# A change to a kernel

A Trainium2 kernel in raw Bass. Each change is traced through the code before it is run; then its result is given, and at the end why.

## The inputs

From the reference program:

~~~python
kernel_name = 'mk_flamingo_gated_d1_seqx_r8_0db9f5'
~~~

The reference program's inputs, by name, type and shape:

~~~text
x: float32 [32, 64, 512]
ctx_4096: float32 [32, 64, 512]
g_xattn: float32 [1]
g_ffn: float32 [1]
L0_xattn_Wq: float32 [512, 4096]
L0_xattn_Wk: float32 [512, 512]
L0_xattn_Wv: float32 [512, 512]
L0_xattn_Wo: float32 [4096, 512]
L0_ffn_router_w: float32 [512, 16]
L0_ffn_router_b: float32 [16]
L0_ffn_router_bias: float32 [16]
L0_ffn_ew1: float32 [16, 512, 128]
L0_ffn_eb1: float32 [16, 128]
L0_ffn_ew2: float32 [16, 512, 128]
L0_ffn_eb2: float32 [16, 128]
L0_ffn_ew3: float32 [16, 128, 512]
L0_ffn_eb3: float32 [16, 512]
L0_ffn_sw1: float32 [512, 256]
L0_ffn_sb1: float32 [256]
L0_ffn_sw2: float32 [512, 256]
L0_ffn_sb2: float32 [256]
L0_ffn_sw3: float32 [256, 512]
L0_ffn_sb3: float32 [512]
~~~

## The kernel

This version passes the check below. Parts that the changes do not touch are left out, as marked.

~~~python
from contextlib import ExitStack
import numpy as np
import concourse.bass as bass
import concourse.mybir as mybir
from concourse.alu_op_type import AluOpType as ALU
ACT = mybir.ActivationFunctionType
AX = mybir.AxisListType
F32 = mybir.dt.float32
F32R = mybir.dt.float32r
P = 128
BATCH = 32
SQ = 64
SC = 64
D = 512
C = D // P
# ... lines 16 to 18 left out
T = BATCH * SQ
TILES = T // P
OCTETS = T // 512
# ... lines 22 to 24 left out
E = 16
# ... lines 26 to 33 left out
    def sb(self, name, shape, dt=F32):
        return self.stack.enter_context(self.nc.sbuf_tensor(name, shape, dt))
# ... lines 36 to 49 left out
def stage_one(nc, a, common, scratch):
# ... lines 51 to 53 left out
    common["stats3"] = kept.enter_context(nc.sbuf_tensor("stats3", [P, TILES, 6], F32))
    common["mean_var3"] = kept.enter_context(nc.sbuf_tensor("mean_var3", [P, TILES, 2], F32))
    common["shared_bias"] = kept.enter_context(nc.sbuf_tensor("shared_bias", [P, 2, 2], F32))
# ... lines 57 to 61 left out
    w_raw = [h.sb(f"w_raw{i}", [P, 1024]) for i in range(2)]
# ... lines 63 to 65 left out
    wq0 = [h.sb(f"wq_{part}0", [P, C, 256], F32R) for part in ("hi", "lo")]
    common.update(w_raw=w_raw, xt0=xt0, wq0=wq0, raw_in=[s.sem(f"raw_in{i}") for i in range(2)],
# ... lines 68 to 70 left out
    def first_piece(buf):
        return buf[:].rearrange("p (c n) -> p c n", c=C)
    with ExitStack() as stack:
        b = Buffers(nc, stack)
        ctx_raw = b.sb("ctx_raw", [P, 4, D])
        kv_raw = [w_raw[0][:], w_raw[1][:], wk_raw[:, 0], wk_raw[:, 1]]
        kv_raw = [part.rearrange("p (c n) -> p c n", c=2) for part in kv_raw]
        wk_hi = b.sb("wk_hi", [P, C, D], F32R)
        wk_lo = b.sb("wk_lo", [P, C, D], F32R)
        wv_hi = b.sb("wv_hi", [P, C, D], F32R)
        wv_lo = b.sb("wv_lo", [P, C, D], F32R)
# ... lines 82 to 85 left out
        normed = [b.sb(f"normed{i}", [P, D]) for i in range(2)]
# ... lines 87 to 96 left out
        x_in = [b.sem(f"x_in{i}") for i in range(OCTETS)]
# ... lines 98 to 126 left out
        def _(sp):
# ... lines 128 to 137 left out
            for o in range(1, OCTETS):
                sp.dma_start(y[:, 4 * o:4 * o + 4, :], x_v[o]).then_inc(x_in[o], 16)
            for o in range(OCTETS):
                for u in range(UNITS):
                    src, i = u % 2, u // 2
                    if u == 7 and o + 1 < OCTETS:
# ... lines 144 to 157 left out
                if o == 1:
                    sp.wait_ge(kv_lo_made, 4)
                    for i in range(2):
                        sp.dma_start(first_piece(w_raw[i]), wq_v[0, :, :, 256 * i:256 * i + 256]
# ... lines 162 to 168 left out
            for i in range(4):
                sp.wait_ge(k_stored[i], 16 * OCTETS)
                sp.wait_ge(v_stored[i], 16 * 4 * OCTETS)
            for i in range(2):
                sp.wait_ge(x_stored[i], 16 * 2 * OCTETS)
# ... lines 174 to 185 left out
        def _(act):
            def std_of(lo, hi):
                act.wait_ge(meanvar_made, hi)
                act.activation(std[:, lo:hi], mean_var[:, lo:hi, 1], ACT.Sqrt, bias=eps[:]).then_inc(std_made, 1)
            def split_hi(piece, hi):
                act.wait_ge(kv_in[piece], 16)
                act.activation(half_of(hi, piece), kv_raw[piece], ACT.Copy,
                               scale=(1.0, SCALE)[piece // 2]).then_inc(kv_hi_made, 1)
            def tok(o, u):
# ... lines 195 to 198 left out
                act.activation(tok_hi[o % 2][:, src, :, i * P:(i + 1) * P], ps_t[u % 2][:],
                               ACT.Copy).then_inc(tok_hi_made, 1)
            def v_copy(o, u):
# ... lines 202 to 205 left out
                act.activation(v_out[u % 4][:], ps_v[u % 2][:].rearrange("p (g d) -> p g d", g=NKV),
                               ACT.Copy).then_inc(v_copied, 1)
# ... lines 208 to 212 left out
            act.activation(ones_r[:], ones[:], ACT.Copy)
            for o in range(OCTETS):
# ... lines 215 to 225 left out
                if o + 1 < OCTETS:
                    tok(o + 1, 0)
                if o == 2:
                    act.wait_ge(common["raw_in"][0], 16)
                    act.activation(wq0[0][:], first_piece(w_raw[0]), ACT.Copy).then_inc(common["w_hi_made"], 1)
        @block.vector
        def _(dve):
            def stats_of(lo, hi):
                for n in range(lo, hi):
                    dve.bn_stats(stats[:, n, :], y[:, n, :]).then_inc(stats_made, 1)
                for n in range(lo, hi):
                    dve.wait_ge(stats_made, n + 1)
                    dve.bn_aggr(mean_var[:, n, :], stats[:, n, :]).then_inc(meanvar_made, 1)
            def rstd_of(lo, hi, count):
                dve.wait_ge(std_made, count)
                dve.reciprocal(rstd[:, lo:hi], std[:, lo:hi]).then_inc(rstd_made, 1)
                dve.wait_ge(rstd_made, count)
            def split_low(piece, lo, hi):
                dve.wait_ge(kv_hi_made, piece + 1)
                dve.scalar_tensor_tensor(out=half_of(lo, piece), in0=kv_raw[piece],
                                         scalar=(1.0, SCALE)[piece // 2], in1=f32(half_of(hi, piece)),
# ... lines 247 to 273 left out
            for o in range(OCTETS):
# ... lines 275 to 287 left out
                for job in range(UNITS):
                    k_copy(o, job)
                    if o + 1 < OCTETS and job in (0, 1):
                        normalise(4 * o + 4 + job)
                    if o + 1 < OCTETS and job == 4:
                        tok_low(o + 1, 0)
                if o == 2:
                    dve.wait_ge(common["w_hi_made"], 1)
                    dve.tensor_tensor(wq0[1][:], first_piece(w_raw[0]), f32(wq0[0][:]),
                                      ALU.subtract).then_inc(common["w_lo_made"], 1)
        @block.tensor
        def _(pe):
# ... lines 300 to 337 left out
            for o in range(OCTETS):
# ... lines 339 to 346 left out
                for job in range(UNITS):
                    if o + 1 < OCTETS and job == 5:
# ... lines 349 to 371 left out
        self.half = (j + 1) % 2
# ... lines 373 to 380 left out
class SecondNorm:
    ROUNDS = ((0, 9), (9, 12), (12, TILES))
    def __init__(self, b, common, signals, normed, x_hi, x_lo, rw, logits_t, roots, banks, fold, bias_copied):
# ... lines 384 to 387 left out
        self.ps_t = [bank[:].rearrange("p (c t) -> p c t", c=C) for bank in (banks[0], banks[1], banks[7])]
        self.ps_l, self.ps_turn = banks[2:4], banks[6]
# ... lines 390 to 407 left out
    def inverse_root(self, pool, k):
        lo, hi = self.ROUNDS[k]
        v, r, w = self.std[:, lo:hi], self.root[:, lo:hi], self.trial[:, lo:hi]
# ... lines 411 to 415 left out
        for i in range(3):
# ... lines 417 to 419 left out
            out = self.rstd[:, lo:hi] if i == 2 else r
# ... lines 421 to 424 left out
    def root_seed(self, dve, k):
        lo, hi = self.ROUNDS[k]
        v, r, w = self.std[:, lo:hi], self.root[:, lo:hi], self.trial[:, lo:hi]
# ... lines 428 to 432 left out
        then(dve.tensor_scalar(v, self.mean_var[:, lo:hi, 1], EPS, None, ALU.add))
# ... lines 434 to 441 left out
    def normalise(self, eng, n):
# ... lines 443 to 445 left out
        elif n == 2:
# ... lines 447 to 453 left out
    def turn(self, pe, n):
# ... lines 455 to 457 left out
        elif n == 0:
            pe.wait_ge(self.signals["q_lo_made"], 128)
        elif n == 2:
# ... lines 461 to 464 left out
    def x_high(self, act, n):
# ... lines 466 to 469 left out
        act.activation(self.x_hi[n // 4][:, :, tokens], self.ps_t[n % 3], ACT.Copy).then_inc(self.x_hi_made, 1)
# ... lines 471 to 475 left out
    def logits(self, pe, o, rw_made):
# ... lines 477 to 481 left out
        elif o >= 2:
# ... lines 483 to 488 left out
    def copy_logits(self, act, o):
# ... lines 490 to 492 left out
        act.activation(self.logits_t[o], self.ps_l[o % 2][0:2 * E, :], ACT.Copy).then_inc(self.logits_t_copied, 1)
# ... lines 494 to 499 left out
def stage_two(nc, a, common, scratch):
    y, ident, gain = common["y"], common["ident"], common["gain_attn"]
    keep = Buffers(nc, common["kept"])
    with ExitStack() as stack:
        b = Buffers(nc, stack)
        wq_hi, wq_lo = [[common["wq0"][k]] + [b.sb(f"wq_{part}{i}", [P, C, 256], F32R) for i in range(1, 4)]
                        for k, part in enumerate(("hi", "lo"))]
        wo_hi = b.sb("wo_hi", [P, HG, D], F32R)
        wo_lo = b.sb("wo_lo", [P, HG, D], F32R)
        w_raw = common["w_raw"]
# ... lines 510 to 515 left out
        kt.append(b.sb("kt1", [P, 2, QB, KEYS], F32R))
        vt.append(b.sb("vt1", [KEYS, QB, 2, DH], F32R))
        q_hi.append(b.sb("q_hi1", [P, QB, HG, SQ], F32R))
        q_lo.append(b.sb("q_lo1", [P, QB, HG, SQ], F32R))
# ... lines 520 to 564 left out
        def piece_raw(i):
            shape = dict(c=C) if i < 4 else dict(c=2)
            return w_raw[i % 2][:].rearrange("p (c n) -> p c n", **shape)
# ... lines 568 to 630 left out
        def scalar(act):
            front = common["front"]
            def split_piece(g, i):
# ... lines 634 to 639 left out
                act.activation(piece_of(wq_hi, wo_hi, i), piece_raw(i), ACT.Copy).then_inc(w_hi_made, 1)
            def query_hi(quad, quad_parity, p):
# ... lines 642 to 644 left out
                act.activation(by_heads(q_hi[quad_parity], p), ps_q[p % 2][:].rearrange("p (h b t) -> p h b t", h=2, b=QB),
                               ACT.Copy).then_inc(q_hi_made, 1)
            def keys_hi(quad, quad_parity):
# ... lines 648 to 650 left out
                act.activation(kt[quad_parity][:, 0], kt_raw[:], ACT.Copy).then_inc(k_hi_made, 1)
            def values_hi(quad, quad_parity):
# ... lines 653 to 655 left out
                act.activation(vt[quad_parity][:, :, 0], vt_raw[:], ACT.Copy).then_inc(v_hi_made, 1)
            def step(s, o, g):
                m, j = s.m, s.j
                if s.scores:
# ... lines 660 to 662 left out
                    act.activation(s_cross[:], ps_s[:, :, 1], ACT.Copy).then_inc(cross_copied, 1)
                if s.pv:
# ... lines 665 to 667 left out
                    act.activation(p_hi[:], ps_p[:].rearrange("k i t -> k (i t)"), ACT.Copy).then_inc(p_hi_made, 1)
# ... lines 669 to 674 left out
                if s.pv:
# ... lines 676 to 678 left out
                    act.activation(o_hi[s.last_parity][:, :, s.last_token], ps_o[:], ACT.Copy).then_inc(o_hi_made, 1)
# ... lines 680 to 700 left out
        def vector(dve):
# ... lines 702 to 729 left out
            def step(s, o, g):
# ... lines 731 to 770 left out
                if isinstance(s.t, int) and m in (120, 125):
                    lo, hi = front.ROUNDS[m // 125]
                    for tile in range(lo, hi):
# ... lines 774 to 884 left out
SLOT = 256
SLOTS = (2 * T + E * (SLOT - 1)) // SLOT
ROOM = -(-SLOTS // 2) * 2
class SharedExpert:
    JOBS = 2 * OCTETS
    DEEP = 4
    def __init__(self, b, up, down, x_hi, x_lo, silu, h_sb, h, ps_up, ps_down, y, bias, bias_copied, gates_copied,
                 stacked, b3):
        self.up, self.down, self.x_hi, self.x_lo = up, down, x_hi, x_lo
        self.silu, self.h_sb, self.h, self.ps_up, self.ps_down = silu, h_sb, h, ps_up, ps_down
        self.y, self.bias, self.bias_copied, self.gates_copied = y, bias, bias_copied, gates_copied
        self.stacked, self.b3 = stacked, b3
        self.raw_in = [b.sem(f"s_raw_in{half}") for half in range(2)]
        self.w_hi_made = b.sem("s_w_hi_made")
        self.w_lo_made = b.sem("s_w_lo_made")
        self.up_done = b.sem("s_up_done")
        self.gate_copied = b.sem("s_gate_copied")
        self.h_made = b.sem("s_h_made")
        self.h_hi_made = b.sem("s_h_hi_made")
        self.h_lo_made = b.sem("s_h_lo_made")
        self.down_done = b.sem("s_down_done")
        self.y_added = b.sem("s_y_added")
    def load(self, sp, a, half, raw):
        n = slice(INTER * half, INTER * half + INTER)
        for i, name in enumerate(("L0_ffn_sw1", "L0_ffn_sw2")):
            sp.dma_start(raw[:, i].rearrange("p (c n) -> p c n", c=C),
                         a[name][:, n].rearrange("(p c) n -> p c n", c=C)).then_inc(self.raw_in[half], 16)
        sp.dma_start(raw[:, 2], a["L0_ffn_sw3"][n, :]).then_inc(self.raw_in[half], 16)
    def split_high(self, act, half, raw):
        act.wait_ge(self.raw_in[half], 48)
        act.activation(self.up[half][0][:], raw[:, 0:2], ACT.Copy)
        act.activation(self.down[half][0][:], raw[:, 2], ACT.Copy).then_inc(self.w_hi_made, 1)
    def split_low(self, dve, half, raw):
        dve.wait_ge(self.w_hi_made, half + 1)
        dve.tensor_tensor(self.up[half][1][:], raw[:, 0:2], f32(self.up[half][0][:]), ALU.subtract)
# ... lines 920 to 926 stand in the diff
        if j == 0:
            act.wait_ge(self.bias_copied, 1)
        if j >= self.DEEP:
            act.wait_ge(self.h_lo_made, j - self.DEEP + 1)
        act.activation(self.silu[r][:], self.pair(j)[0][:], ACT.Silu, bias=self.bias[:, 0, half:half + 1])
        act.activation(self.h_sb[r][:], self.pair(j)[1][:], ACT.Identity,
# ... lines 933 to 939 stand in the diff
        dve.wait_ge(self.gate_copied, j + 1)
        dve.tensor_tensor(self.h_sb[r][:], self.silu[r][:], self.h_sb[r][:], ALU.mult).then_inc(self.h_made, 1)
    def dve_low(self, dve, j):
        h_hi, h_lo = self.h[j // 2][j % 2]
        dve.wait_ge(self.h_hi_made, j + 1)
        dve.tensor_tensor(h_lo[:], self.h_sb[j % self.DEEP][:], f32(h_hi[:]), ALU.subtract).then_inc(self.h_lo_made, 1)
    def dve_add(self, dve, n, gain):
        dve.wait_ge(self.down_done, n + 1)
        dve.scalar_tensor_tensor(out=self.y[:, n, :], in0=self.ps_down[n % 8][:], scalar=gain[:],
                                 in1=self.y[:, n, :], op0=ALU.mult, op1=ALU.add).then_inc(self.y_added, 1)
    def pe_up(self, pe, j, k, lo=0, hi=C):
        o, half = j // 2, j % 2
# ... lines 952 to 959 stand in the diff
        for c in range(lo, hi):
            n = slice(INTER * c, INTER * c + INTER)
            last = three_pass(pe, self.pair(j)[k][:], w_hi[:, k, n], w_lo[:, k, n], self.x_hi[o][:, c, :],
                              self.x_lo[o][:, c, :], c == 0, c == C - 1)
        if k == 1 and hi == C:
            last.then_inc(self.up_done, 1)
    def pe_down(self, pe, n):
        bank, tokens = self.ps_down[n % 8], slice(n % 4 * P, n % 4 * P + P)
        if n >= 8:
            pe.wait_ge(self.y_added, n - 7)
        for half in range(2):
            h_hi, h_lo = self.h[n // 4][half]
            three_pass(pe, bank[:], h_hi[:, tokens], h_lo[:, tokens], self.down[half][0][:], self.down[half][1][:],
                       half == 0, False)
        pe.matmul(bank[:], self.stacked[:, P * n:P * n + P], self.b3[:], start=False, stop=True
                  ).then_inc(self.down_done, 1)
def stage_three(nc, a, common, scratch, out):
    y, ident, gain, ones_r = common["y"], common["ident"], common["gain_ffn"], common["ones_r"]
    signals = common["signals"]
    xn = nc.dram_tensor("xn_table", (T, D), F32, kind="Internal").ap()
    COLS = 2 * SLOTS
    NOWHERE = 4 * T
    CONSTS = 22
    with ExitStack() as stack:
        b = Buffers(nc, stack)
        with ExitStack() as after_up:
# ... lines 986 to 997 stand in the diff
        x_hi, x_lo = x_parts[0::2], x_parts[1::2]
        moe = {
            "x_hi": x_hi,
            "x_lo": x_lo,
            "shared_bias": common["shared_bias"],
            "slot_bias": b.sb("slot_bias", [P, 2, ROOM]),
            "slot_expert": b.sb("slot_expert", [P, ROOM], mybir.dt.int32),
            "slot_token": b.sb("slot_token", [P, COLS], mybir.dt.uint32),
            "slot_row": b.sb("slot_row", [P, COLS], mybir.dt.uint32),
            "slot_gate": b.sb("slot_gate", [P, COLS]),
        }
        biases = [b.sb(f"biases{i}", [P, 2]) for i in range(2)]
        with ExitStack() as up_front:
            e = Buffers(nc, up_front)
            s_silu = [e.sb(f"s_silu{i}", [P, 512]) for i in range(SharedExpert.DEEP)]
            s_h_sb = [e.sb(f"s_h_sb{i}", [P, 512]) for i in range(SharedExpert.DEEP)]
        work = [[b.sb(f"{name}{i}", [P, 512], dt) for i in range(2)]
                for name, dt in (("silu", F32), ("h_sb", F32), ("h_hi", F32R), ("h_lo", F32R))]
        with ExitStack() as early:
            e = Buffers(nc, early)
            normed = [e.sb(f"normed3_{i}", [P, D]) for i in range(2, RING)]
        with ExitStack() as middle:
            e = Buffers(nc, middle)
            hot_row = [e.sb(f"hot_row{i}", [P, TILES // 2, P]) for i in range(2)]
            hot_col = [e.sb("hot_col0", [P, TILES // 2, 2, COLS])]
        y2_early = [b.sb(f"y2_early{i}", [P, 2, D])[:] for i in range(3)]
        with ExitStack() as up_front:
            e = Buffers(nc, up_front)
            sw_up = [[e.sb(f"sw_up_{part}0", [P, 2, 512], F32R) for part in ("hi", "lo")]]
        y_out = [b.sb(f"y_out{i}", [P, 2, D]) for i in range(2)]
        sw_down = [[b.sb(f"sw_down_{part}0", [P, 512], F32R) for part in ("hi", "lo")]]
        w_raw = [b.sb(f"w3_raw{i}", [P, 3, 512]) for i in range(2)]
        rows_in = [b.sb(f"rows_in{i}", [P, 2, D]) for i in range(2)]
        sw_raw = w_raw
        with ExitStack() as early:
            e = Buffers(nc, early)
            e.sb("apart4", [P, 41912 // 4])
            normed = [e.sb(f"normed3_{i}", [P, D]) for i in range(2)] + normed
            eps = e.sb("eps3", [P, 1])
            spare = e.sb("spare3", [P, 1])
            std = e.sb("std3", [P, TILES])
            rstd = e.sb("rstd3", [P, TILES])
            root = e.sb("root3", [P, TILES])
            trial = e.sb("trial3", [P, TILES])
            fold = e.sb("fold", [2 * E, E])
            rw_raw = e.sb("rw_raw", [P, C, E])
            rw = e.sb("rw", [P, C, 2, E], F32R)
            rb = e.sb("rb", [P, E])
# ... lines 1046 to 1048 left out
        with ExitStack() as behind:
            e = Buffers(nc, behind)
            e.sb("apart0", [P, 41912 // 4])
            sw_down.append([e.sb(f"sw_down_{part}1", [P, 512], F32R) for part in ("hi", "lo")])
        with ExitStack() as middle:
            e = Buffers(nc, middle)
            hot_col.append(e.sb("hot_col1", [P, TILES // 2, 2, COLS]))
# ... lines 1056 to 1084 left out
            before = e.sb("before", [P, E, E])
# ... lines 1086 to 1094 left out
            earlier_r = e.sb("earlier_r", [P, P], F32R)
            gates_t = [rows_in[1][0:2 * E, i] for i in range(2)]
            logits_t = [rows_in[i // 2][0:2 * E, i % 2] for i in range(4)]
            probs = logits
            chosen = [both[:, i] for i in range(2)]
            full = ties[:].rearrange("p n g h -> p (n g h)")[:, 0:E * (T // SLOT)].rearrange("p (e k) -> p e k", e=E)
            pairs = beats[:].rearrange("p n g h -> p n (g h)")
            ends = both[:].rearrange("p i n e -> p (i n e)").rearrange("p (r e) -> p r e", e=E)
            places = masked
            gates = e.sb("gates3", [P, TILES, 32])
        with ExitStack() as second_half:
            e = Buffers(nc, second_half)
            e.sb("apart7", [P, 7168])
            sw_up.append([e.sb(f"sw_up_{part}1", [P, 2, 512], F32R) for part in ("hi", "lo")])
            b3_raw = e.sb("b3_raw", [32, D])[:]
        with ExitStack() as last:
            e = Buffers(nc, last)
            y2_pairs = y2_early + [e.sb(f"y2_{k}", [P, 2, D])[:] for k in range(10)]
        y2_pairs += [buf[:, 0:2] for buf in (*rows_in, *w_raw)]
        y2 = [y2_pairs[2 * p:2 * p + 2] for p in range(TILES // 2)]
        xs_hi = [b.sb(f"xs_hi{i}", [P, C, SLOT], F32R) for i in range(2)]
        xs_lo = [b.sb(f"xs_lo{i}", [P, C, SLOT], F32R) for i in range(2)]
        w_parts = [[b.sb(f"w3_{part}{i}", [P, 3, 512], F32R) for part in ("hi", "lo")] for i in range(2)]
        w_hi, w_lo = zip(*w_parts)
        silu, h_sb, h_hi, h_lo = [[buf[:, 0:SLOT] for buf in pair] for pair in work]
        banks = [b.ps(f"bank{i}", [P, 512]) for i in range(8)]
        ps_t = [bank[:].rearrange("p (c t) -> p c t", c=C) for bank in banks[0:2]]
        ps_turn = banks[6]
        ps_rank = banks[2][:, 0:(TILES + 1) * E]
        ps_slots = banks[2][:, (TILES + 1) * E:(TILES + 1) * E + 2 * COLS]
        ps_bias = banks[3]
        ps_g = banks[6:8]
        ps_up = [bank[:].rearrange("p (k t) -> p k t", k=2) for bank in banks[2:4]]
        ps_down = banks[4:8]
# ... lines 1129 to 1135 stand in the diff
        consts_made = b.sem("consts3_made")
        common["front"] = front = SecondNorm(b, common, signals, normed, x_hi, x_lo, rw, logits_t,
                                             (rstd, std, root, trial, eps, spare), banks, fold, bias_copied)
        xn_stored, transposed, x_lo_made = front.xn_stored, front.transposed, front.x_lo_made
        logits_turned = front.logits_turned
        small_hi_made = b.sem("small_hi_made")
        small_lo_made = b.sem("small_lo_made")
        bias_turned = b.sem("bias_turned")
        routed = b.sem("routed")
        logits_made = b.sem("logits_made")
        exp_made = b.sem("exp3_made")
        mask_made = b.sem("mask_made")
        ranked = b.sem("ranked")
        experts_made = b.sem("experts_made")
        slot_bias_done = b.sem("slot_bias_done")
# ... lines 1151 to 1166 left out
        up_done = b.sem("up_done")
        silu_made = b.sem("silu_made")
        h_made = b.sem("h_made")
        h_hi_made = b.sem("h_hi_made")
        h_lo_made = b.sem("h_lo_made")
        down_done = b.sem("down_done")
        y_out_made = b.sem("y_out_made")
        y_scattered = [b.sem(f"y_scattered{i}") for i in range(2)]
        y2_in = [b.sem(f"y2_in{p}") for p in range(TILES // 2)]
        y_done = b.sem("y_done")
        y2_added = b.sem("y2_added")
        stored = b.sem("stored")
        line = lambda name: a[name].rearrange("(a b) -> a b", a=1)
        small = [(rw_raw[:], a["L0_ffn_router_w"].rearrange("(p c) e -> p c e", c=C)),
                 (rb[:], line("L0_ffn_router_b").to_broadcast([P, E])),
                 (rbias[:], line("L0_ffn_router_bias").to_broadcast([P, E])),
                 (shared_rows[0:2], a["L0_ffn_sb1"].rearrange("(s n) -> s n", s=2)),
                 (shared_rows[2:4], a["L0_ffn_sb2"].rearrange("(s n) -> s n", s=2)),
                 (bias_rows[0][:], a["L0_ffn_eb1"]),
                 (bias_rows[1][:], a["L0_ffn_eb2"])]
        SMALL = 16 * len(small)
        xn_v = xn.rearrange("(n p) d -> n p d", p=P)
        choices_y = scratch["slots_y"]
# ... lines 1190 to 1195 stand in the diff
            for s in range(4):
                slot(s, s % 2)
            with eng.Fori(2, LAST // 2 - 1) as k:
                slot(2 * k, 0)
                slot(2 * k + 1, 1)
            for s in range(LAST // 2 * 2 - 2, SLOTS):
                slot(s, s % 2)
        sync_two, scalar_two, vector_two, tensor_two = common["two"]
        def act_extra(act, m):
            if m == 124:
                act.wait_ge(small_in, SMALL)
                act.activation(rw[:, :, 0], rw_raw[:], ACT.Copy).then_inc(small_hi_made, 1)
            if m == 128:
                shared.split_high(act, 0, sw_raw[0])
                act.wait_ge(consts_made, 1)
# ... lines 1211 to 1213 left out
        def dve_extra(dve, m):
            if m == 124:
# ... lines 1216 to 1218 left out
                dve.tensor_copy(moe["shared_bias"][:].rearrange("p i s -> p (i s)"),
                                banks[7][:, 0:4]).then_inc(bias_copied, 1)
            if m == 130:
                shared.split_low(dve, 0, sw_raw[0])
        def pe_extra(pe, m):
            if m == 124:
                pe.wait_ge(small_in, SMALL)
                pe.transpose(banks[7][:, 0:4], shared_rows[:], ident[0:4, 0:4]).then_inc(bias_turned, 1)
# ... lines 1227 to 1231 left out
        def _(sp):
# ... lines 1233 to 1245 left out
            sp.wait_ge(consts_made, 5)
            sp.dma_start(b3_raw[0:E], a["L0_ffn_eb3"]).then_inc(b3_in, 16)
            sp.dma_start(b3_raw[E:E + 1], line("L0_ffn_sb3")).then_inc(b3_in, 16)
            def load_w(s, r):
                if late(s, 2):
                    sp.wait_ge(w_up_lo_made, s - 1)
                    sp.wait_ge(w_down_lo_made, s - 1)
                column = slice(s, s + 1) if isinstance(s, int) else bass.ds(s, 1)
                e = sp.value_load(moe["slot_expert"][0:1, column], min_val=0, max_val=E - 1)
                for i, name in enumerate(("L0_ffn_ew1", "L0_ffn_ew2")):
                    sp.dma_start(w_raw[r][:, i].rearrange("p (c n) -> p c n", c=C),
                                 a[name][e].rearrange("(p c) n -> p c n", c=C)).then_inc(w_in[r], 16)
                sp.dma_start(w_raw[r][:, 2], a["L0_ffn_ew3"][e]).then_inc(w_in[r], 16)
            sp.wait_ge(experts_made, 2)
            over_slots(sp, load_w)
            sp.wait_ge(y_scattered[0], 32 * (SLOTS - SLOTS // 2))
            sp.wait_ge(y_scattered[1], 32 * (SLOTS // 2))
            for q in range(TILES // 2):
                for i in range(2):
                    sp.dma_start(y2[q][i], choices_v[q, i]).then_inc(y2_in[q], 16)
            for q in range(TILES // 2):
                sp.wait_ge(y_done, q + 1)
                sp.dma_start(out_v[q], y[:, 2 * q:2 * q + 2, :]).then_inc(stored, 16)
            sp.wait_ge(stored, 16 * TILES // 2)
        @block.gpsimd
        def _(pool):
            def iota(dst, step, base=0, per_partition=0):
                pool.iota(dst, pattern=[[step, dst.shape[1]]], base=base, channel_multiplier=per_partition,
                          allow_small_or_imprecise_dtypes=True).then_inc(consts_made, 1)
            def gates_low(i):
                pool.wait_ge(gates_hi_made, i + 1)
                pool.wait_ge(gates_copied, i + 1)
                tokens = slice(512 * i, 512 * i + 512)
                pool.tensor_tensor(stacked[32:64, tokens], gates_t[i % 2], f32(stacked[0:32, tokens]),
                                   ALU.subtract).then_inc(gates_lo_made, 1)
            pool.memset(eps[:], EPS).then_inc(consts_made, 1)
# ... lines 1282 to 1317 left out
            pool.wait_ge(logits_turned, OCTETS)
            pool.memset(rows_in[0][:], 0.0).then_inc(consts_made, 1)
            def gather(s):
# ... lines 1321 to 1323 left out
                for half in range(2):
                    pool.indirect_dma_start(
                        out=rows_in[r][:, half], out_offset=None, in_=xn,
# ... lines 1327 to 1329 left out
            def scatter(s):
                pool.wait_ge(y_out_made, 2 * s + 2)
                for half in range(2):
                    pool.indirect_dma_start(
                        out=choices_y, out_offset=bass.IndirectOffsetOnAxis(
                            ap=moe["slot_row"][:, 2 * s + half:2 * s + half + 1], axis=0),
                        in_=y_out[s % 2][:, half], in_offset=None,
# ... lines 1337 to 1340 left out
            pool.memset(rows_in[1][:], 0.0).then_inc(consts_made, 1)
# ... lines 1342 to 1348 left out
            for s in range(2, SLOTS + 4):
                if s < SLOTS:
# ... lines 1351 to 1354 left out
        def _(act):
# ... lines 1356 to 1362 left out
            lo, hi = front.ROUNDS[2]
            act.activation(std[:, lo:hi], front.mean_var[:, lo:hi, 1], ACT.Sqrt, bias=eps[:]).then_inc(front.std_made, 1)
# ... lines 1365 to 1371 left out
            act.activation(earlier_r[:], earlier[:], ACT.Copy).then_inc(small_hi_made, 1)
            for i in range(2):
                act.activation(bias_rows_hi[i][:], bias_rows[i][:], ACT.Copy).then_inc(small_hi_made, 1)
            def gates_high(i):
                act.wait_ge(gates_turned, i + 1)
                tokens = slice(512 * i, 512 * i + 512)
                act.activation(stacked[0:32, tokens], ps_g[i % 2][0:32, :], ACT.Copy)
                act.activation(stacked[64:96, tokens], ps_g[i % 2][0:32, :], ACT.Copy).then_inc(gates_hi_made, 1)
                if i >= 2:
                    act.wait_ge(gates_lo_made, i - 1)
                act.activation(gates_t[i % 2], ps_g[i % 2][0:32, :], ACT.Copy).then_inc(gates_copied, 1)
            shared.act_up(act, 0)
            shared.act_up(act, 1)
            shared.act_up(act, 2)
            gates_high(0)
            gates_high(1)
            shared.act_up(act, 3)
# ... lines 1389 to 1391 left out
            act.activation(b3[0:32], b3_raw, ACT.Copy)
            act.activation(b3[32:64], b3_raw, ACT.Copy).then_inc(small_hi_made, 1)
            shared.act_high(act, 0)
            shared.act_high(act, 1)
            shared.act_up(act, 4)
            shared.act_high(act, 2)
            shared.act_up(act, 5)
            shared.act_high(act, 3)
            def xs_high(s, r):
                for half in range(2):
                    act.wait_ge(turned, 2 * s + half + 1)
                    if late(s, 2):
                        act.wait_ge(up_done, s - 1)
                    act.activation(xs_hi[r][:, :, P * half:P * half + P], ps_t[half], ACT.Copy).then_inc(xs_hi_made, 1)
            def w_up_high(s, r):
                act.wait_ge(w_in[r], 24 * (s - r) + 48)
                if late(s, 2):
                    act.wait_ge(up_done, s - 1)
                act.activation(w_hi[r][:, 0:2], w_raw[r][:, 0:2], ACT.Copy).then_inc(w_up_hi_made, 1)
            def w_down_high(s, r):
                if late(s, 2):
                    act.wait_ge(down_done, 2 * s - 2)
                act.activation(w_hi[r][:, 2], w_raw[r][:, 2], ACT.Copy).then_inc(w_down_hi_made, 1)
            def evacuate(s, r):
                for half in range(2):
# ... lines 1417 to 1420 left out
                    act.activation(y_out[r][:, half], ps_down[2 * r + half][:], ACT.Copy,
                                   scale=moe["slot_gate"][:, c]).then_inc(y_out_made, 1)
            def slot(s, r):
# ... lines 1424 to 1426 left out
                act.wait_ge(up_done, s + 1)
                if late(s, 2):
                    act.wait_ge(h_made, s - 1)
                act.activation(silu[r], ps_up[r][:, 0], ACT.Silu, bias=biases[r][:, 0:1]).then_inc(silu_made, 1)
                act.wait_ge(h_made, s + 1)
                if late(s, 2):
                    act.wait_ge(down_done, 2 * s - 2)
                act.activation(h_hi[r], h_sb[r], ACT.Copy).then_inc(h_hi_made, 1)
                if late(s, 1):
                    evacuate(s - 1, 1 - r)
                if not (isinstance(s, int) and s == LAST):
                    w_down_high(s + 1, 1 - r)
            act.wait_ge(slots_made, 3)
            shared.act_high(act, 4)
            w_up_high(0, 0)
            w_down_high(0, 0)
# ... lines 1443 to 1454 stand in the diff
            def link(ins):
                count[0] += 1
                ins.then_inc(routed, 1)
                dve.wait_ge(routed, count[0])
            def spread(v, width):
                return v.unsqueeze(2).to_broadcast([P, v.shape[1], width])
            def along(v, steps=TILES):
                return v.unsqueeze(1).to_broadcast([P, steps, v.shape[1]])
            vector_two(dve)
            lo, hi = front.ROUNDS[2]
            dve.wait_ge(front.std_made, 1)
            dve.reciprocal(rstd[:, lo:hi], std[:, lo:hi]).then_inc(front.rstd_made, 1)
            for n in range(12, 15):
                front.normalise(dve, n)
# ... lines 1469 to 1477 left out
            dve.wait_ge(logits_turned, OCTETS)
# ... lines 1479 to 1551 left out
            shared.dve_product(dve, 0)
            shared.dve_product(dve, 1)
            shared.dve_low(dve, 0)
            shared.dve_low(dve, 1)
# ... lines 1556 to 1568 left out
            shared.dve_product(dve, 2)
            shared.dve_product(dve, 3)
# ... lines 1571 to 1573 left out
            shared.dve_low(dve, 2)
            shared.dve_low(dve, 3)
            dve.wait_ge(small_hi_made, 5)
            dve.tensor_tensor(b3[64:96], b3_raw, f32(b3[0:32]), ALU.subtract).then_inc(small_lo_made, 1)
            shared.dve_product(dve, 4)
            shared.dve_product(dve, 5)
            shared.dve_low(dve, 4)
            def xs_low(s, r):
                for half in range(2):
                    dve.wait_ge(xs_hi_made, 2 * s + half + 1)
                    part = slice(P * half, P * half + P)
                    dve.tensor_tensor(xs_lo[r][:, :, part], ps_t[half], f32(xs_hi[r][:, :, part]),
                                      ALU.subtract).then_inc(xs_lo_made, 1)
            def w_up_low(s, r):
                dve.wait_ge(w_up_hi_made, s + 1)
                dve.tensor_tensor(w_lo[r][:, 0:2], w_raw[r][:, 0:2], f32(w_hi[r][:, 0:2]), ALU.subtract)
# ... lines 1590 to 1592 left out
            def w_down_low(s, r):
                dve.wait_ge(w_down_hi_made, s + 1)
                dve.tensor_tensor(w_lo[r][:, 2], w_raw[r][:, 2], f32(w_hi[r][:, 2]), ALU.subtract
                                  ).then_inc(w_down_lo_made, 1)
            def slot(s, r):
                if not (isinstance(s, int) and s == LAST):
                    xs_low(s + 1, 1 - r)
                    w_up_low(s + 1, 1 - r)
                if late(s, 2):
                    dve.wait_ge(h_lo_made, s - 1)
                dve.wait_ge(silu_made, s + 1)
                dve.scalar_tensor_tensor(out=h_sb[r], in0=ps_up[r][:, 1], scalar=biases[r][:, 1:2], in1=silu[r],
                                         op0=ALU.add, op1=ALU.mult).then_inc(h_made, 1)
                dve.wait_ge(h_hi_made, s + 1)
                dve.tensor_tensor(h_lo[r], h_sb[r], f32(h_hi[r]), ALU.subtract).then_inc(h_lo_made, 1)
                if not (isinstance(s, int) and s == LAST):
                    w_down_low(s + 1, 1 - r)
            w_up_low(0, 0)
            w_down_low(0, 0)
# ... lines 1612 to 1621 stand in the diff
                dve.wait_ge(y2_in[q], 32)
                for i in range(2):
                    if i:
                        dve.wait_ge(y2_added, q + 1)
                    else:
                        dve.wait_ge(shared.y_added, 2 * q + 2)
                    dve.tensor_tensor(y[:, 2 * q:2 * q + 2], y[:, 2 * q:2 * q + 2], y2[q][i],
                                      ALU.add).then_inc(y_done if i else y2_added, 1)
                if q < 4:
                    shared.dve_add(dve, 8 + 2 * q, gain)
                    shared.dve_add(dve, 9 + 2 * q, gain)
        @block.tensor
        def _(pe):
            tensor_two(pe)
            front.logits(pe, 1, small_lo_made)
# ... lines 1637 to 1644 left out
            for o in range(2, OCTETS):
# ... lines 1646 to 1648 left out
            for part in range(2):
                shared.pe_up(pe, 0, part)
            pe.wait_ge(logits_made, 1)
            for part in range(2):
                shared.pe_up(pe, 1, part)
            shared.pe_up(pe, 2, 0)
# ... lines 1655 to 1662 left out
            def turn_gates(i):
                if i >= 2:
                    pe.wait_ge(gates_copied, i - 1)
# ... lines 1666 to 1668 left out
            shared.pe_up(pe, 2, 1)
# ... lines 1670 to 1672 left out
            for part in range(2):
                shared.pe_up(pe, 3, part)
            turn_gates(2)
            turn_gates(3)
            for q in range(4):
                pe.wait_ge(hot_made, q + 1)
                for n in range(8):
                    last = pe.matmul(ps_slots, hot_row[q % 2][:, n], hot_col[q % 2][:, n].rearrange("p k s -> p (k s)"),
                                     start=q == 0 and n == 0, stop=q == 3 and n == 7)
                last.then_inc(hot_used, 1)
                if q < 3:
                    shared.pe_up(pe, 4 + q // 2, q % 2)
            shared.pe_up(pe, 5, 1)
            pe.wait_ge(experts_made, 2)
            pe.wait_ge(small_lo_made, 3)
            for i in range(2):
                slots = ps_bias[:, ROOM * i:ROOM * i + ROOM]
# ... lines 1690 to 1697 stand in the diff
                        pe.wait_ge(x_in[r], 16 * (s - r) + 32)
                    if late(s, 1):
                        pe.wait_ge(xs_lo_made, 2 * s + half - 1)
                    for c in range(C):
                        last = pe.transpose(ps_t[half][:, c, :], by_part(rows_in[r][:, half], c), ident[:])
                    last.then_inc(turned, 1)
            def up(s, r):
                pe.wait_ge(w_up_lo_made, s + 1)
                pe.wait_ge(xs_lo_made, 2 * s + 2)
                if late(s, 2):
                    pe.wait_ge(h_made, s - 1)
                for k in range(2):
                    for c in range(C):
                        n = slice(INTER * c, INTER * c + INTER)
                        last = three_pass(pe, ps_up[r][:, k], w_hi[r][:, k, n], w_lo[r][:, k, n],
                                          xs_hi[r][:, c, :], xs_lo[r][:, c, :], c == 0, c == C - 1)
                last.then_inc(up_done, 1)
            def down(s, r):
                pe.wait_ge(h_lo_made, s + 1)
                pe.wait_ge(w_down_lo_made, s + 1)
                for half in range(2):
                    if late(s, 2):
                        pe.wait_ge(y_out_made, 2 * s + half - 3)
                    part = slice(P * half, P * half + P)
                    three_pass(pe, ps_down[2 * r + half][:], h_hi[r][:, part], h_lo[r][:, part], w_hi[r][:, 2],
                               w_lo[r][:, 2], True, True).then_inc(down_done, 1)
            def slot(s, r):
                if not (isinstance(s, int) and s == LAST):
                    turn(s + 1, 1 - r)
                up(s, r)
                if late(s, 1):
# ... lines 1729 to 1745 stand in the diff
       'L0_ffn_router_w', 'L0_ffn_router_b', 'L0_ffn_router_bias', 'L0_ffn_ew1', 'L0_ffn_eb1',
       'L0_ffn_ew2', 'L0_ffn_eb2', 'L0_ffn_ew3', 'L0_ffn_eb3', 'L0_ffn_sw1', 'L0_ffn_sb1',
       'L0_ffn_sw2', 'L0_ffn_sb2', 'L0_ffn_sw3', 'L0_ffn_sb3']
def program(nc, a, out):
    scratch = {
        "x": nc.dram_tensor("x_scratch", (QUADS, P, 2, C, 256), F32, kind="Internal").ap(),
        "k": nc.dram_tensor("k_scratch", (NKV, QUADS, P, 2 * QB * KEYS), F32, kind="Internal").ap(),
        "v": nc.dram_tensor("v_scratch", (NKV, QUADS, KEYS, QB, 2, DH), F32, kind="Internal").ap(),
        "slots_x": nc.dram_tensor("slots_x", (ROOM * SLOT, D), F32, kind="Internal").ap(),
        "slots_y": nc.dram_tensor("slots_y", (SLOTS * SLOT, D), F32, kind="Internal").ap(),
    }
    with ExitStack() as stack:
        b = Buffers(nc, stack)
        common = {
            "y": b.sb("y", [P, TILES, D]),
# ... lines 1761 to 1768 left out
def kernel(**inputs):
# ... lines 1770 to 1778 left out
    out = nc.dram_tensor("out_0", (BATCH, SQ, D), F32, kind="ExternalOutput").ap()
# ... lines 1780 to 1782 left out
~~~

## The check

Each version is built for the chip and then run in the instruction-level simulator with its race detector on. The run must end, and the outputs must be finite and agree with the reference within bounds. A version can fail by a data race, a semaphore race, a deadlock, NaN or inf, wrong values, a read of memory that it has not written, or a refusal by the build. The simulator fills memory that was never written with NaN and refuses most reads of bytes that still belong to an earlier tile.

## Change 1, to the kernel above

~~~diff
--- before.py
+++ after.py
@@ -920,7 +920,7 @@
         dve.tensor_tensor(self.down[half][1][:], raw[:, 2], f32(self.down[half][0][:]),
                           ALU.subtract).then_inc(self.w_lo_made, 1)
     def pair(self, j):
-        return self.ps_up[2 if j == self.JOBS - 1 else j % 2]
+        return self.ps_up[j % 2]
     def act_up(self, act, j):
         r, half = j % self.DEEP, j % 2
         act.wait_ge(self.up_done, j + 1)
@@ -933,7 +933,8 @@
                        bias=self.bias[:, 1, half:half + 1]).then_inc(self.gate_copied, 1)
     def act_high(self, act, j):
         act.wait_ge(self.h_made, j + 1)
-        act.wait_ge(self.up_done, j // 2 * 2 + 2)
+        if j != self.JOBS - 2:
+            act.wait_ge(self.up_done, j // 2 * 2 + 2)
         act.activation(self.h[j // 2][j % 2][0][:], self.h_sb[j % self.DEEP][:], ACT.Copy).then_inc(self.h_hi_made, 1)
     def dve_product(self, dve, j):
         r = j % self.DEEP
@@ -952,8 +953,6 @@
         if k == 0 and lo == 0:
             if j < 2:
                 pe.wait_ge(self.w_lo_made, half + 1)
-            elif j == self.JOBS - 1:
-                pe.wait_ge(self.gates_copied, OCTETS)
             else:
                 pe.wait_ge(self.gate_copied, j - 1)
         w_hi, w_lo = self.up[half]
@@ -986,12 +985,17 @@
             e = Buffers(nc, after_up)
             h = []
             for o in range(OCTETS):
-                h.append([[e.sb(f"sh_{part}{half}{o}", [P, 512], F32R) for part in ("hi", "lo")] for half in range(2)])
+                if o < OCTETS - 1:
+                    h.append([[e.sb(f"sh_{part}{half}{o}", [P, 512], F32R) for part in ("hi", "lo")]
+                              for half in range(2)])
+                else:
+                    h.append([beside, [e.sb(f"sh_{part}1{o}", [P, 512], F32R) for part in ("hi", "lo")]])
                 if o == 0:
                     stacked = e.sb("stacked", [3 * 32, T], F32R)
                 if o == 1:
                     b3 = e.sb("b3", [3 * 32, D], F32R)
-                    e.sb("apart5", [P, 3 * 512])
+                    beside = [e.sb(f"sh_{part}0{OCTETS - 1}", [P, 512], F32R) for part in ("hi", "lo")]
+                    e.sb("apart5", [P, 512])
                 if o == 2:
                     e.sb("apart6", [P, T])
         x_parts = [b.sb(f"x_{part}{o}", [P, C, 512], F32R) for o in range(OCTETS) for part in ("hi", "lo")]
@@ -1129,7 +1133,7 @@
         bias_copied = b.sem("bias_copied")
         gates_copied = b.sem("gates_copied")
         shared = SharedExpert(b, sw_up, sw_down, x_hi, x_lo, s_silu, s_h_sb, h,
-                              [banks[4:6], banks[0:2], banks[6:8]], [banks[i] for i in (0, 1, 3, 6, 7, 2, 4, 5)], y,
+                              [banks[4:6], banks[0:2]], [banks[i] for i in (3, 6, 7, 2, 4, 5, 0, 1)], y,
                               common["shared_bias"], bias_copied, gates_copied, stacked, b3)
         small_in = b.sem("small_in")
         b3_in = b.sem("b3_in")
@@ -1190,6 +1194,7 @@
         choices_v = choices_y[0:2 * T].rearrange("(i q t p) d -> q i p t d", i=2, t=2, p=P)
         out_v = out.rearrange("b s d -> (b s) d").rearrange("(o i p) d -> o p i d", i=2, p=P)
         LAST = SLOTS - 1
+        LATE = SharedExpert.JOBS - 1
         def late(s, m):
             return not isinstance(s, int) or s >= m
         def over_slots(eng, slot):
@@ -1443,12 +1448,12 @@
             shared.act_up(act, 6)
             shared.act_high(act, 5)
             xs_high(0, 0)
-            shared.act_up(act, 7)
             shared.act_high(act, 6)
-            shared.act_high(act, 7)
-            act.wait_ge(shared.h_lo_made, shared.JOBS)
+            act.wait_ge(shared.h_lo_made, LATE)
             over_slots(act, slot)
             evacuate(LAST, LAST % 2)
+            shared.act_up(act, LATE)
+            shared.act_high(act, LATE)
         @block.vector
         def _(dve):
             count = [0]
@@ -1612,10 +1617,10 @@
             shared.dve_low(dve, 5)
             xs_low(0, 0)
             shared.dve_product(dve, 6)
-            shared.dve_product(dve, 7)
             shared.dve_low(dve, 6)
-            shared.dve_low(dve, 7)
             over_slots(dve, slot)
+            shared.dve_product(dve, LATE)
+            shared.dve_low(dve, LATE)
             for n in range(8):
                 shared.dve_add(dve, n, gain)
             for q in range(TILES // 2):
@@ -1690,8 +1695,7 @@
                 pe.matmul(slots, bias_rows_hi[i][:], slot_hot[:], start=True, stop=False)
                 last = pe.matmul(slots, bias_rows_lo[i][:], slot_hot[:], start=False, stop=True)
             last.then_inc(slot_bias_done, 1)
-            for part in range(2):
-                shared.pe_up(pe, 6, part)
+            shared.pe_up(pe, 6, 0)
             def turn(s, r):
                 for half in range(2):
                     if half == 0:
@@ -1729,17 +1733,23 @@
                     down(s - 1, 1 - r)
             pe.wait_ge(shared.gate_copied, 6)
             turn(0, 0)
-            for part in range(2):
-                shared.pe_up(pe, 7, part)
+            shared.pe_up(pe, 6, 1)
+            pe.wait_ge(gates_copied, OCTETS)
+            pe.wait_ge(shared.gate_copied, LATE)
             pe.wait_ge(slots_made, 3)
             over_slots(pe, slot)
             down(LAST, LAST % 2)
+            for part in range(2):
+                shared.pe_up(pe, LATE, part)
             pe.wait_ge(small_lo_made, 4)
             pe.wait_ge(gates_lo_made, OCTETS)
-            pe.wait_ge(shared.h_lo_made, shared.JOBS)
             for n in range(TILES):
-                if n in (3, 6):
-                    pe.wait_ge(y_out_made, 2 * SLOTS - 2 if n == 3 else 2 * SLOTS)
+                if n in (1, 4):
+                    pe.wait_ge(y_out_made, 2 * SLOTS - 2 if n == 1 else 2 * SLOTS)
+                if n == 6:
+                    pe.wait_ge(shared.gate_copied, shared.JOBS)
+                if n == TILES - 4:
+                    pe.wait_ge(shared.h_lo_made, shared.JOBS)
                 shared.pe_down(pe, n)
     common["kept"].close()
 INS = ['x', 'ctx_4096', 'g_xattn', 'g_ffn', 'L0_xattn_Wq', 'L0_xattn_Wk', 'L0_xattn_Wv', 'L0_xattn_Wo',
~~~

### Trace

1. The hunks, in order.
 - `pair`: job 7 moves from `ps_up[2]` (banks 6, 7) to `ps_up[1]` (banks 0, 1).
 - `act_high`: job 6 drops its `up_done` wait.
 - `pe_up`: job 7 waits `gate_copied` 6 instead of `gates_copied`.
 - h layout: `h[3][0]` becomes `beside`, next to `b3`; `apart5` shrinks from 3*512 to 512.
 - `SharedExpert(...)`: `ps_up` loses its third pair, and `ps_down` is ordered banks 3, 6, 7, 2, 4, 5, 0, 1.
 - `LATE = 7`.
 - ACT, DVE and PE: job 7 moves behind `over_slots`. On PE, `pe_up(6, 1)` moves behind `turn(0, 0)`, and new waits on `gates_copied`, `gate_copied` and `h_lo_made` appear.

2. Constants. T = 2048, TILES = 16, OCTETS = 4, JOBS = 8. SLOTS = (4096 + 4080)//256 = 31, LAST = 30, ROOM = 32. Slot 29 has r = 1 and slot 30 has r = 0.

3. Layout of the `after_up` stack over `x_parts`, which reuses its space at 8192 bytes per part. `h[0]` covers 0–8192 (x_hi0) and `stacked` 8192–16384 (x_lo0). `h[1]` covers 16384–24576 and `b3` 24576–26624. `beside` takes 26624–30720 and `apart5` 30720–32768, both inside x_lo1. `h[2]` is at 32768 and `apart6` at 40960. `h[3][1]` takes 49152–53248, the first half of x_hi3. Every later offset is kept.

4. Can `act_high(6)` write `beside` while x_lo1 is still read? Jobs 2 and 3 are the last readers. `act_high(6)` waits `h_made` 7; `dve_product(6)` waited `gate_copied` 7; `act_up(6)` waited `up_done` 7. Job 3 is long finished, and the dropped wait for 8 is not needed for these bytes. Job 7 can still read x_hi3 and x_lo3, since `h[3][1]` is written only under `up_done` 8 in `act_high(7)`.

5. PSUM before the slots. `pe_up(6, 0)` writes bank 4 after `gate_copied` 5 (job 4). `turn(0, 0)` writes banks 0 and 1 after `pe.wait_ge(shared.gate_copied, 6)`, which covers job 5. `pe_up(6, 1)` writes bank 5. Slots use banks 4–7 for `ps_down`; `gates_copied` OCTETS frees 6 and 7, and `gate_copied` 7 frees 4 and 5.

6. Does this order deadlock? ACT runs `act_up(6)` before `xs_high(0, 0)`. `act_up(6)` needs `up_done` 7, which PE gives after `turn(0, 0)` without needing `xs_high`. Then `xs_high`, `xs_low`, product 6, high 6 and low 6 follow, and ACT's `h_lo_made` 7 is reached. At the end, PE issues job 7 after `down(LAST)`, ACT evacuates slot 30 and runs `act_up(7)`, and DVE follows. No cycle is visible.

7. PSUM for job 7. Banks 0 and 1 were `ps_t`. `up(30)` waits `xs_lo_made` 62, so the ACT and DVE reads of the last turn are over.

8. PSUM for `pe_down`.
 - n = 0 uses bank 3, read by slot 29's `h_made` instruction, which is covered by the `h_lo_made` wait in `down(30)`.
 - n = 1, 2 use banks 6, 7, slot 29's down output: `y_out_made` 60.
 - n = 3 uses bank 2, slot 30's up output, covered likewise.
 - n = 4, 5 use banks 4, 5: `y_out_made` 62.
 - n = 6, 7 use banks 0, 1: `gate_copied` 8 follows both ACT reads of job 7.
 - n = 8 onward waits `y_added`, and tiles 12–15 read `h[3]` after `h_lo_made` 8.
 Tiles 0–11 read `h[0..2]`. DVE made their low parts before the `xs_low` and `w_up_low` work that PE's later slots waited on.

9. Work buffers of job 7, r = 3. `up_front` holds s_silu0–3 and s_h_sb0–3, 16384 bytes, and `work` then reuses them as silu, h_sb, h_hi, h_lo pairs. So `s_silu[3]` is h_sb1 and `s_h_sb[3]` is h_lo1. `act_up(7)` waits `up_done` 8, which PE raises after `down(29)` and `down(30)`. The Trainium skill's TensorE page says matmuls start and end in program order, so those reads are over. Safe.

10. Weights of job 7. `pe_up` takes `w_hi, w_lo = self.up[half]` with half = 1, so `sw_up[1]`. Who owns those bytes during the slots? It is allocated in `second_half`:
 `e.sb("apart7", [P, 7168])` is 28672 bytes, then `sw_up_hi1` at 28672–32768 and `sw_up_lo1` at 32768–36864, then `b3_raw`. That stack closes.

11. After it, and after `last` closes, the permanent buffers begin at the same base. xs_hi0, xs_hi1, xs_lo0, xs_lo1 are 4*256*4 = 4096 bytes each, 0–16384. `w_parts` are 6144 each: w3_hi0 16384–22528, w3_lo0 22528–28672, w3_hi1 28672–34816, w3_lo1 34816–40960. So `sw_up_hi1` is exactly `w_hi[1][:, 0:2]`, and `sw_up_lo1` is `w_hi[1][:, 2]` plus the first 2048 bytes of `w_lo[1]`.

12. Could an unprinted allocation shift the base? Lines 1046–1048 and 1056–1084 are left out. The spacers `apart0` and `apart4` are 41912 bytes, only 952 above 40960, and `apart7` equals the start of w3_hi1 to the byte. A shift of at most 952 would still leave most of `sw_up[1]` overlapped. By contrast `sw_down[1]` sits behind the 41912 bytes of `apart0`, past the slot buffers, because `pe_down` has always read it after the slots.

13. What happens to the bytes? `act.activation(w_hi[r][:, 0:2], w_raw[r][:, 0:2], ACT.Copy)` runs for slots 1, 3, ..., 29 with r = 1. `w_up_low` and `w_down_low` write `w_lo[1]` and `w_down_high` writes `w_hi[1][:, 2]`. Before the change PE finished job 7 ahead of `over_slots`, and ACT's `act_up(7)` held back these writes. Now job 7 runs after `down(LAST)`, and no printed line reloads or splits the shared half 1 weights again.

14. Is it a race instead? ACT passed `act_up(6)` with `up_done` 7 before the slot loop, so jobs 1, 3 and 5 had finished reading. The last writes, slot 29's, are ordered before job 7 by `up(29)`'s `w_up_lo_made` 30 and `down(29)`'s `w_down_lo_made` 30. These writes and job 7's reads are ordered.

15. Values. Job 7 multiplies x of tokens 1536–2047 by slot 29's expert weights as the high part, and by its down weights plus a low residue as the low part. Everything is written and finite. Half 1 of the shared expert is then wrong for 512 tokens, and `dve_add` for n = 12..15 adds it into y through `gain`.

16. Weighing. The PSUM, h and work-buffer moves close, and no cycle appears. The overwritten `sw_up[1]` is certain on every schedule, so the forecast is a run that ends with finite, wrong output in the last 512 tokens. A refusal of those stale bytes is less likely, since raw buffers with shared addresses carry valid written data.

Verdict before the run: it gives wrong values (chance of passing: 4 in 100).

### Result

The version read memory that it had not written, or went out of bounds.

~~~text
RuntimeError: Attempt to read data for sbuf tensor sw_up_hi1 (id: 215) accessed memory that's potentially conflicting with
  - w3_hi1 (line 35, 
~~~

## Trying a fix

Steps 11 and 13 found it: job 7 reads `sw_up_hi1` (id 215) after slots 1 to 29 wrote its bytes as `w3_hi1`, the conflicting tensor allocated at line 35. The message is cut after that. `sw_up_lo1` shares the fault; both need a copy kept elsewhere.

~~~diff
--- before.py
+++ after.py
@@ -956,5 +956,5 @@
             else:
                 pe.wait_ge(self.gate_copied, j - 1)
-        w_hi, w_lo = self.up[half]
+        w_hi, w_lo = self.up[2 if j == self.JOBS - 1 else half]
         for c in range(lo, hi):
             n = slice(INTER * c, INTER * c + INTER)
@@ -998,5 +998,5 @@
                     e.sb("apart5", [P, 512])
                 if o == 2:
-                    e.sb("apart6", [P, T])
+                    late_up = [e.sb(f"sw_up_{part}2", [P, 2, 512], F32R) for part in ("hi", "lo")]
         x_parts = [b.sb(f"x_{part}{o}", [P, C, 512], F32R) for o in range(OCTETS) for part in ("hi", "lo")]
         x_hi, x_lo = x_parts[0::2], x_parts[1::2]
@@ -1111,4 +1111,5 @@
             e.sb("apart7", [P, 7168])
             sw_up.append([e.sb(f"sw_up_{part}1", [P, 2, 512], F32R) for part in ("hi", "lo")])
+            sw_up.append(late_up)
             b3_raw = e.sb("b3_raw", [32, D])[:]
         with ExitStack() as last:
@@ -1450,4 +1451,6 @@
             xs_high(0, 0)
             shared.act_high(act, 6)
+            for k in range(2):
+                act.activation(late_up[k][:], f32(sw_up[1][k][:]), ACT.Copy)
             act.wait_ge(shared.h_lo_made, LATE)
             over_slots(act, slot)
~~~

The two 4096-byte copies fill the 8192 bytes of `apart6` over x_lo2, last read by job 5. ACT copies after `up_done` 7 and before slot 1's splits; the slot semaphores order PE's job 7 behind the copies. Neither slots nor `y2` loads touch x_lo2. Left-out users of those bytes, or a fault hidden by this one in the late PSUM order, are the remaining risks, and they weigh little. Chance of passing: 83 in 100.

The patched version failed with a data race.

~~~text
RaceCondition: Single-core race (core 0)
WRITE(w3_hi1) without proper synchronization with prior op READ(sw_up_hi1) which is Activation instruction #1264, but this WRITE is only synchronized with Activation instructions through #1263.
Prior Instruction I-4133 : ACT Activation out=[dt.float32r@sw_up_hi2_set:[[1024, 128], [1, 1024]]] in=[dt.float32@sw_up_hi1_set:[[1024, 128], [1, 1024]], 0, 1, 0] func=ActivationFunctionType.Copy 
Current Instruction I-4141 : ACT Activation wait:S[slot_w_in1]>=48 out=[dt.float32r@w3_hi1_set:[[1536, 128], [1, 1024]]] in=[dt.float32@w3_raw1_set:[[1536, 128], [1, 1024]], 0, 1, 0] func=ActivationFunctionType.Copy  update:S[w_up_hi_made]++1
~~~

### A second try, on top of the first

The first try's cause holds, and `sw_up[1]` does need a copy; its patch fell short. I-4133, ACT instruction #1264, is the new copy, reading `sw_up_hi1`. I-4141, also on ACT, writes `w3_hi1` for slot 1 with only `slot_w_in1` waited for on the instruction itself, and it is synchronised with ACT through #1263. Queue order on ACT is not accepted as completion. The copies need increments and ACT a wait before `over_slots`. `w_hi_made` serves: each `split_high` adds one, likely two in all from the two halves, so the copies bring it to 4. The new increments follow the counted ones and their waits, which `up_done` 7 proves through `w_lo_made`. One wait there covers all later overwrites.

~~~diff
--- before.py
+++ after.py
@@ -1452,5 +1452,6 @@
             shared.act_high(act, 6)
             for k in range(2):
-                act.activation(late_up[k][:], f32(sw_up[1][k][:]), ACT.Copy)
+                act.activation(late_up[k][:], f32(sw_up[1][k][:]), ACT.Copy).then_inc(shared.w_hi_made, 1)
+            act.wait_ge(shared.w_hi_made, 4)
             act.wait_ge(shared.h_lo_made, LATE)
             over_slots(act, slot)
~~~

With `w_hi_made` at 4, both reads of `sw_up[1]` are complete before ACT enters the slots, and DVE, PE and the `y2` loads inherit that through ACT's later increments. Nothing else is held, so no cycle arises. A left-out third `split_high` would weaken the count, which is unlikely. Job 7's late use of the `h_sb1` and `h_lo1` bytes and the PSUM banks is still unproven by a run, though recounting finds them ordered. Chance of passing: 84 in 100.

The patched version passed the check.

The run confirms that ACT's wait closes the race and that job 7 reads intact weights from `late_up`; no chip ran it. The patch cures the fault. It gives up the 8192 spare bytes and adds two ACT copies and a wait before the slots. The count 4 rests on a guess that left-out lines call `split_high` only for half 1. The first forecast, "are the remaining risks", was false: the copies also lacked a completion wait.

## Why change 1 failed

The deciding rule, from the check's description and the first message, is that most reads are refused when their bytes now belong to another buffer. Before the change PE issued job 7 ahead of `over_slots`, and `act_up(7)` held ACT back until those reads were over.

The first try showed a second rule, which its race message gives: a later activation's write on ACT must be synchronised with the completion of an earlier activation's read of the same bytes on ACT. Queue order on ACT is not counted.

A chip would be harmed by the first fault: by the code, job 7 would multiply by slot 29's expert weights for tokens 1536 to 2047 (not run). The second message comes from the race detector alone; no run shows whether a chip would be harmed without the wait between ACT's copy and ACT's later write.

The trace in hindsight. Steps 10 to 13 found the exact overlap, and their offsets recount correctly. Step 16 went wrong: "A refusal of those stale bytes is less likely, since raw buffers with shared addresses carry valid written data." It assumed that the simulator judges only whether bytes were written, not which buffer they belong to. The stated check says it "refuses most reads of bytes that still belong to an earlier tile", and that sentence was there to apply. Contrast step 9: `s_silu[3]` also shares bytes with a slot buffer, but `act_up` writes it again before `dve_product` reads it. Applying that distinction to the weights would have forecast the refused read before the run. Step 15's wrong values describe what execution would yield without the refusal; the run stops at the read first. The patched version keeps the late job by giving its weights bytes that no slot buffer shares, and by waiting for the copies.

To carry over. When a job moves behind a loop, list every operand it reads and look for a buffer sharing its address that the loop writes. If the job does not rewrite the operand first, this simulator refuses most such reads before any wrong value appears, even when all accesses are ordered. A copy that saves the operand must be known complete, by a wait or an explicit drain, before its source is overwritten, on the same engine too.
